# Two-layer graph network with residual layer norms: raw engine programs, ring-of-three buffers, split-precision matmuls and a software pipeline over 32 batches

A Trainium2 kernel in raw Bass, reviewed for correctness before it was run.

## The reference

~~~python
import numpy as np
import jax
import jax.numpy as jnp
def _softmax(x, axis=-1):
    return jax.nn.softmax(x, axis=axis)
def _gelu(x):
    return jax.nn.gelu(x, approximate=True)
def _silu(x):
    return jax.nn.silu(x)
def _sigmoid(x):
    return jax.nn.sigmoid(x)
def _layernorm(x, axis=-1, eps=1e-05):
    m = jnp.mean(x, axis=axis, keepdims=True)
    v = jnp.var(x, axis=axis, keepdims=True)
    return (x - m) / jnp.sqrt(v + eps)
def _scatter_add(tgt, idx, src, axis=0):
    return tgt.at[idx].add(src)
def _segment_sum(src, seg, n):
    return jax.ops.segment_sum(src, seg, n)
kernel_name = 'mk_adj_resnorm_d2_adj_r2_fbef66'
def setup_inputs(seed: int=0):
    np.random.seed(seed)
    _w = jnp.asarray
    def _rec_inputs():
        import jax
        import jax.numpy as jnp
        _gk = jax.random.key(seed)
        x = -0.0003929 + 0.9999 * jax.random.normal(jax.random.fold_in(_gk, 1), (32, 256, 256), jnp.float32)
        _a = jax.random.bernoulli(jax.random.fold_in(_gk, 2), 0.0078125, (256, 256))
        _a = jnp.logical_or(_a, jnp.eye(256, dtype=bool))
        _af = _a.astype(jnp.float32)
        _af = _af * jax.random.uniform(jax.random.fold_in(_gk, 3), (256, 256), jnp.float32, 0.05, 1)
        adj = _af
        return (x, adj)
    x, adj = _rec_inputs()
    def _L0_gnn_setup():
        import jax, jax.numpy as jnp
        import numpy as np
        B, N, D, O = (8, 2048, 256, 256)
        key = jax.random.key(seed)
        k1, k2, k3, k4 = jax.random.split(key, 4)
        x = jax.random.normal(k1, (B, N, D), dtype=jnp.float32)
        adj = jax.random.uniform(k2, (N, N), dtype=jnp.float32)
        weight = jax.random.normal(k3, (D, O), dtype=jnp.float32) * 0.02
        bias = jax.random.normal(k4, (O,), dtype=jnp.float32) * 0.02
        return {'x': x, 'adj': adj, 'weight': weight, 'bias': bias}
    _L0_gnn_all = _L0_gnn_setup()
    _L0_gnn_in = {k: v for k, v in _L0_gnn_all.items() if k in ('weight', 'bias')}
    del _L0_gnn_all
    def _L1_gnn_setup():
        import jax, jax.numpy as jnp
        import numpy as np
        B, N, D = (8, 1024, 256)
        key = jax.random.key(seed)
        k1, k2, k3, k4, k5 = jax.random.split(key, 5)
        neuron_states = jax.random.normal(k1, (B, N, D), dtype=jnp.float32)
        adjacency = jax.random.randint(k2, (N, N), 0, 2).astype(jnp.float32)
        scale = 1.0 / np.sqrt(D)
        Wq = jax.random.normal(k3, (D, D), dtype=jnp.float32) * scale
        Wk = jax.random.normal(k4, (D, D), dtype=jnp.float32) * scale
        Wv = jax.random.normal(k5, (D, D), dtype=jnp.float32) * scale
        return {'neuron_states': neuron_states, 'adjacency': adjacency, 'Wq': Wq, 'Wk': Wk, 'Wv': Wv}
    _L1_gnn_all = _L1_gnn_setup()
    _L1_gnn_in = {k: v for k, v in _L1_gnn_all.items() if k in ('Wq', 'Wk', 'Wv')}
    del _L1_gnn_all
    return {'x': x, 'adj': adj, 'L0_gnn_weight': _L0_gnn_in['weight'], 'L0_gnn_bias': _L0_gnn_in['bias'], 'L1_gnn_Wq': _L1_gnn_in['Wq'], 'L1_gnn_Wk': _L1_gnn_in['Wk'], 'L1_gnn_Wv': _L1_gnn_in['Wv']}
def reference(x, adj, L0_gnn_weight, L0_gnn_bias, L1_gnn_Wq, L1_gnn_Wk, L1_gnn_Wv):
    import jax
    import jax.numpy as jnp
    def _L0_gnn_ref(x, adj, weight, bias):
        import jax, jax.numpy as jnp
        import numpy as np
        B, N, D, O = (8, 2048, 256, 256)
        y = jnp.einsum('nm,bmd->bnd', adj, x)
        out = jnp.einsum('bnd,do->bno', y, weight) + bias
        return out
    def _L1_gnn_ref(neuron_states, adjacency, Wq, Wk, Wv):
        import jax, jax.numpy as jnp
        import numpy as np
        B, N, D = (8, 1024, 256)
        q = jnp.einsum('bnd,ed->bne', neuron_states, Wq)
        k = jnp.einsum('bnd,ed->bne', neuron_states, Wk)
        v = jnp.einsum('bnd,ed->bne', neuron_states, Wv)
        rel = jnp.einsum('bnd,bmd->bnm', q, k)
        rel = adjacency.T[None, :, :] * rel
        rel = rel / jnp.linalg.norm(rel, axis=2, keepdims=True)
        return jnp.einsum('bnm,bmd->bnd', rel, v)
    x = _layernorm(x + _L0_gnn_ref(x, adj, L0_gnn_weight, L0_gnn_bias), axis=-1)
    x = _layernorm(x + _L1_gnn_ref(x, adj, L1_gnn_Wq, L1_gnn_Wk, L1_gnn_Wv), axis=-1)
    return x
_drawn_inputs = setup_inputs
def setup_inputs(seed=0):
    import zlib
    import numpy as np
    out = dict(_drawn_inputs(seed))
    spreads = {}
    factors = {}
    for name, (base, spread) in spreads.items():
        noise = np.random.default_rng([zlib.crc32(name.encode()), seed]).standard_normal(out[name].shape)
        drawn = base * np.exp(spread * noise) if base else spread * noise
        out[name] = jnp.asarray(drawn.astype(out[name].dtype))
    for name, factor in factors.items():
        out[name] = (out[name] * factor).astype(out[name].dtype)
    return out
~~~

## The kernel

A first version; none has passed the check yet.

The kernel runs both graph layers and both residual layer norms for 32 batches in one launch. All weights stay in SBUF, and Wq and Wk are folded into one matrix A = WqᵀWk. Each large product is made of three float32r matmul groups on a high and a low part, which keeps nearly fp32 accuracy. Five hand-synchronised engine programs work on batches at different lags over three buffer slots and eight PSUM banks, with the head and tail peeled off a runtime loop.

~~~python
from contextlib import ExitStack
import concourse.bass as bass
from concourse import mybir
P = 128
EPS = 1e-5
RING = 3
ALU = mybir.AluOpType
ACT = mybir.ActivationFunctionType
F32 = mybir.dt.float32
F32R = mybir.dt.float32r
def gnn_two_layers(nc, x, adj, w, bias, wq, wk, wv, out):
    B, N, D = x.shape
    T = N // P
    C = D // P
    assert T == 2 and C == 2 and N == D
    LAST_LAG = 3
    FIRST_TURN = 2
    END_TURN = (B - 1) // RING
    PEELED_HEAD = range(0, RING * FIRST_TURN)
    PEELED_TAIL = range(RING * END_TURN, B + LAST_LAG)
    class Batch:
        def __init__(self, turn, k, lag):
            self.b = RING * turn + (k - lag)
            self.slot = (k - lag) % RING
            self.uses = turn + (k - lag) // RING
            self.fixed = isinstance(turn, int)
            self.runs = not self.fixed or 0 <= self.b < B
            self.bank_reused = not self.fixed or self.b >= 1
            self.slot_reused = not self.fixed or self.b >= RING
            self.first = self.fixed and self.b == 0
    with ExitStack() as ctx:
        def sb(name, shape, dt=F32):
            return ctx.enter_context(nc.sbuf_tensor(name, shape, dt))
        def bank(name):
            return ctx.enter_context(nc.psum_tensor(name, [P, 2, 256], F32))
        def sem(name):
            return ctx.enter_context(nc.semaphore(name))
        def ring(name, shape, dt=F32):
            return [sb(f"{name}{i}", shape, dt) for i in range(RING)]
        ident = sb("ident", [P, P])
        eps = sb("eps", [P, 1])
        adj_in = sb("adj_in", [P, T, N])
        w_in = sb("w_in", [P, C, D])
        wq_in = sb("wq_in", [P, C, D])
        wk_in = sb("wk_in", [P, C, D])
        wv_in = sb("wv_in", [P, C, D])
        bias_in = sb("bias_in", [P, T, D])
        adjT = sb("adjT", [P, T, N])
        adjT_h, adjT_l = sb("adjT_h", [P, T, N], F32R), sb("adjT_l", [P, T, N], F32R)
        w_h, w_l = sb("w_h", [P, C, D], F32R), sb("w_l", [P, C, D], F32R)
        a_h, a_l = sb("a_h", [P, C, D], F32R), sb("a_l", [P, C, D], F32R)
        wvT_h, wvT_l = sb("wvT_h", [P, C, D], F32R), sb("wvT_l", [P, C, D], F32R)
        x_in = ring("x_in", [P, T, D])
        x_h, x_l = ring("x_h", [P, T, D], F32R), ring("x_l", [P, T, D], F32R)
        xb = ring("xb", [P, T, D])
        yT_h, yT_l = ring("yT_h", [P, C, N], F32R), ring("yT_l", [P, C, N], F32R)
        r = ring("r", [P, T, D])
        x1 = ring("x1", [P, T, D])
        x1T_h, x1T_l = ring("x1T_h", [P, C, N], F32R), ring("x1T_l", [P, C, N], F32R)
        gT_h, gT_l = ring("gT_h", [P, C, N], F32R), ring("gT_l", [P, C, N], F32R)
        v_h, v_l = ring("v_h", [P, T, D], F32R), ring("v_l", [P, T, D], F32R)
        s = ring("s", [P, T, N])
        s_sq = ring("s_sq", [P, T, N])
        sT_h, sT_l = ring("sT_h", [P, T, N], F32R), ring("sT_l", [P, T, N], F32R)
        r2 = ring("r2", [P, T, D])
        x2 = ring("x2", [P, T, D])
        st1, st2 = ring("st1", [P, T, 6]), ring("st2", [P, T, 6])
        mv1, mv2 = ring("mv1", [P, T, 2]), ring("mv2", [P, T, 2])
        std1, std2 = ring("std1", [P, T]), ring("std2", [P, T])
        rstd1, rstd2 = ring("rstd1", [P, T]), ring("rstd2", [P, T])
        shift1, shift2 = ring("shift1", [P, T]), ring("shift2", [P, T])
        ssq, norm, inv_norm = ring("ssq", [P, T]), ring("norm", [P, T]), ring("inv_norm", [P, T])
        ps_y, ps_h, ps_x1T, ps_g = bank("ps_y"), bank("ps_h"), bank("ps_x1T"), bank("ps_g")
        ps_v, ps_rel, ps_sT, ps_o = bank("ps_v"), bank("ps_rel"), bank("ps_sT"), bank("ps_o")
        adj_loaded, w_loaded, bias_loaded = sem("adj_loaded"), sem("w_loaded"), sem("bias_loaded")
        wqk_loaded, wv_loaded = sem("wqk_loaded"), sem("wv_loaded")
        x_loaded = [sem(f"x_loaded{i}") for i in range(RING)]
        stored = [sem(f"stored{i}") for i in range(RING)]
        ident_zeroed, ident_ready, eps_ready = sem("ident_zeroed"), sem("ident_ready"), sem("eps_ready")
        adjT_done, adjT_h_ready, adjT_ready = sem("adjT_done"), sem("adjT_h_ready"), sem("adjT_ready")
        w_h_ready, w_ready = sem("w_h_ready"), sem("w_ready")
        a_done, a_h_ready, a_ready = sem("a_done"), sem("a_h_ready"), sem("a_ready")
        wvT_done, wvT_h_ready, wvT_ready = sem("wvT_done"), sem("wvT_h_ready"), sem("wvT_ready")
        y_done, h_done, x1T_done, g_done = sem("y_done"), sem("h_done"), sem("x1T_done"), sem("g_done")
        v_done, rel_done, sT_done, o_done = sem("v_done"), sem("rel_done"), sem("sT_done"), sem("o_done")
        x_h_ready, x_l_ready = sem("x_h_ready"), sem("x_l_ready")
        yT_h_ready, yT_l_ready = sem("yT_h_ready"), sem("yT_l_ready")
        x1T_h_ready, x1T_l_ready = sem("x1T_h_ready"), sem("x1T_l_ready")
        gT_h_ready, gT_l_ready = sem("gT_h_ready"), sem("gT_l_ready")
        v_h_ready, v_l_ready = sem("v_h_ready"), sem("v_l_ready")
        sT_h_ready, sT_l_ready = sem("sT_h_ready"), sem("sT_l_ready")
        xb_ready, r_ready, s_ready, ssq_ready = sem("xb_ready"), sem("r_ready"), sem("s_ready"), sem("ssq_ready")
        norm_ready, inv_norm_ready = sem("norm_ready"), sem("inv_norm_ready")
        r2_halves, x1_ready, x2_halves = sem("r2_halves"), sem("x1_ready"), sem("x2_halves")
        st1_halves, st2_halves, mv1_ready, mv2_ready = sem("st1_halves"), sem("st2_halves"), sem("mv1_ready"), sem("mv2_ready")
        std1_ready, std2_ready, rstd1_ready, rstd2_ready = sem("std1_ready"), sem("std2_ready"), sem("rstd1_ready"), sem("rstd2_ready")
        shift1_ready, shift2_ready = sem("shift1_ready"), sem("shift2_ready")
        x_v = x.rearrange("b (p t) d -> b p t d", t=T)
        out_v = out.rearrange("b (p t) d -> b p t d", t=T)
        block = ctx.enter_context(nc.Block())
        @block.sync
        def _(sp):
            sp.dma_start(adj_in[:], adj.rearrange("(p t) m -> p t m", t=T)).then_inc(adj_loaded, 16)
            def load_x(turn, k):
                b = Batch(turn, k, -2)
                if b.runs:
                    if b.slot_reused:
                        sp.wait_ge(x_h_ready, b.b - RING + 1)
                        sp.wait_ge(x_l_ready, b.b - RING + 1)
                        sp.wait_ge(xb_ready, b.b - RING + 1)
                    sp.dma_start(x_in[b.slot][:], x_v[b.b]).then_inc(x_loaded[b.slot], 16)
            def store(turn, k):
                b = Batch(turn, k, 3)
                if b.runs:
                    sp.wait_ge(x2_halves, 2 * b.b + 2)
                    sp.dma_start(out_v[b.b], x2[b.slot][:]).then_inc(stored[b.slot], 16)
            load_x(-1, 1)
            sp.dma_start(w_in[:], w.rearrange("(c p) o -> p c o", p=P)).then_inc(w_loaded, 16)
            load_x(-1, 2)
            sp.dma_start(wq_in[:], wq.rearrange("(p c) d -> p c d", c=C)).then_inc(wqk_loaded, 16)
            sp.dma_start(wk_in[:], wk.rearrange("(p c) d -> p c d", c=C)).then_inc(wqk_loaded, 16)
            sp.dma_start(wv_in[:], wv.rearrange("(c p) d -> p c d", p=P)).then_inc(wv_loaded, 16)
            for i in PEELED_HEAD:
                load_x(i // RING, i % RING)
                store(i // RING, i % RING)
            with sp.Fori(FIRST_TURN, END_TURN) as turn:
                for k in range(RING):
                    load_x(turn, k)
                    store(turn, k)
            for i in PEELED_TAIL:
                load_x(i // RING, i % RING)
                store(i // RING, i % RING)
            for slot in range(RING):
                sp.wait_ge(stored[slot], 16 * len(range(slot, B, RING)))
        @block.tensor
        def _(pe):
            def product(bank_, stat_h, stat_l, mov_h, mov_l, wait_hi, wait_lo):
                wait_hi()
                for j in range(2):
                    cut = slice(j * P, (j + 1) * P)
                    for c in range(2):
                        nc.tensor.matmul(bank_[:, j], stat_h[:, c, cut], mov_h[:, c], start=(c == 0), stop=False)
                    if j == 0:
                        wait_lo()
                    for c in range(2):
                        nc.tensor.matmul(bank_[:, j], stat_h[:, c, cut], mov_l[:, c], start=False, stop=False)
                    for c in range(2):
                        last = nc.tensor.matmul(bank_[:, j], stat_l[:, c, cut], mov_h[:, c], start=False, stop=(c == 1))
                return last
            def step(turn, k):
                b = Batch(turn, k, 0)
                if b.runs:
                    if b.bank_reused:
                        pe.wait_ge(yT_l_ready, b.b)
                    product(ps_y, x_h[b.slot], x_l[b.slot], adjT_h, adjT_l,
                            lambda: pe.wait_ge(x_h_ready, b.b + 1),
                            lambda: pe.wait_ge(x_l_ready, b.b + 1)).then_inc(y_done, 1)
                b = Batch(turn, k, 1)
                if b.runs:
                    pe.wait_ge(x1_ready, b.b + 1)
                    if b.bank_reused:
                        pe.wait_ge(x1T_l_ready, b.b)
                    for c in range(C):
                        for t in range(T):
                            last = nc.tensor.transpose(ps_x1T[:, c, t * P:(t + 1) * P],
                                                       x1[b.slot][:, t, c * P:(c + 1) * P], ident[:])
                    last.then_inc(x1T_done, 1)
                b = Batch(turn, k, 2)
                if b.runs:
                    if b.bank_reused:
                        pe.wait_ge(s_ready, b.b)
                    product(ps_rel, gT_h[b.slot], gT_l[b.slot], x1T_h[b.slot], x1T_l[b.slot],
                            lambda: pe.wait_ge(gT_h_ready, b.b + 1),
                            lambda: pe.wait_ge(gT_l_ready, b.b + 1)).then_inc(rel_done, 1)
                b = Batch(turn, k, 0)
                if b.runs:
                    if b.first:
                        pe.wait_ge(w_ready, 1)
                    if b.bank_reused:
                        pe.wait_ge(r_ready, b.b)
                    product(ps_h, yT_h[b.slot], yT_l[b.slot], w_h, w_l,
                            lambda: pe.wait_ge(yT_h_ready, b.b + 1),
                            lambda: pe.wait_ge(yT_l_ready, b.b + 1)).then_inc(h_done, 1)
                b = Batch(turn, k, 2)
                if b.runs:
                    pe.wait_ge(s_ready, b.b + 1)
                    if b.bank_reused:
                        pe.wait_ge(sT_l_ready, b.b)
                    for u in range(T):
                        for t in range(T):
                            last = nc.tensor.transpose(ps_sT[:, u, t * P:(t + 1) * P],
                                                       s[b.slot][:, t, u * P:(u + 1) * P], ident[:])
                    last.then_inc(sT_done, 1)
                b = Batch(turn, k, 1)
                if b.runs:
                    if b.bank_reused:
                        pe.wait_ge(gT_l_ready, b.b)
                    product(ps_g, a_h, a_l, x1T_h[b.slot], x1T_l[b.slot],
                            lambda: pe.wait_ge(x1T_h_ready, b.b + 1),
                            lambda: pe.wait_ge(x1T_l_ready, b.b + 1)).then_inc(g_done, 1)
                    if b.bank_reused:
                        pe.wait_ge(v_l_ready, b.b)
                    product(ps_v, x1T_h[b.slot], x1T_l[b.slot], wvT_h, wvT_l,
                            lambda: pe.wait_ge(x1T_h_ready, b.b + 1),
                            lambda: pe.wait_ge(x1T_l_ready, b.b + 1)).then_inc(v_done, 1)
                b = Batch(turn, k, 2)
                if b.runs:
                    pe.wait_ge(v_l_ready, b.b + 1)
                    if b.bank_reused:
                        pe.wait_ge(r2_halves, 2 * b.b)
                    product(ps_o, sT_h[b.slot], sT_l[b.slot], v_h[b.slot], v_l[b.slot],
                            lambda: pe.wait_ge(sT_h_ready, b.b + 1),
                            lambda: pe.wait_ge(sT_l_ready, b.b + 1)).then_inc(o_done, 1)
            pe.wait_ge(ident_ready, 1)
            pe.wait_ge(adj_loaded, 16)
            for u in range(T):
                for t in range(T):
                    last = nc.tensor.transpose(ps_sT[:, u, t * P:(t + 1) * P],
                                               adj_in[:, t, u::T], ident[:])
            last.then_inc(adjT_done, 1)
            pe.wait_ge(adjT_ready, 1)
            step(0, 0)
            pe.wait_ge(wqk_loaded, 32)
            for j in range(C):
                for c in range(C):
                    last = nc.tensor.matmul(ps_g[:, j], wq_in[:, c, j * P:(j + 1) * P], wk_in[:, c],
                                            start=(c == 0), stop=(c == C - 1))
            last.then_inc(a_done, 1)
            pe.wait_ge(wv_loaded, 16)
            for c in range(C):
                for e in range(C):
                    last = nc.tensor.transpose(ps_v[:, c, e * P:(e + 1) * P],
                                               wv_in[:, e, c * P:(c + 1) * P], ident[:])
            last.then_inc(wvT_done, 1)
            pe.wait_ge(a_ready, 1)
            pe.wait_ge(wvT_ready, 1)
            for i in PEELED_HEAD[1:]:
                step(i // RING, i % RING)
            with pe.Fori(FIRST_TURN, END_TURN) as turn:
                for k in range(RING):
                    step(turn, k)
            for i in PEELED_TAIL:
                step(i // RING, i % RING)
        @block.scalar
        def _(act):
            def step(turn, k):
                b = Batch(turn, k, 0)
                if b.runs:
                    act.wait_ge(y_done, b.b + 1)
                    if b.slot_reused:
                        act.wait_ge(h_done, b.b - RING + 1)
                    nc.scalar.copy(yT_h[b.slot][:], ps_y[:]).then_inc(yT_h_ready, 1)
                b = Batch(turn, k, 1)
                if b.runs:
                    act.wait_ge(x1T_done, b.b + 1)
                    if b.slot_reused:
                        act.wait_ge(rel_done, b.b - RING + 1)
                    nc.scalar.copy(x1T_h[b.slot][:], ps_x1T[:]).then_inc(x1T_h_ready, 1)
                b = Batch(turn, k, 3)
                if b.runs:
                    act.wait_ge(mv2_ready, 2 * b.b + 2)
                    nc.scalar.activation(std2[b.slot][:], mv2[b.slot][:, :, 1], ACT.Sqrt,
                                         bias=eps[:, 0:1]).then_inc(std2_ready, 1)
                b = Batch(turn, k, -1)
                if b.runs:
                    act.wait_ge(x_loaded[b.slot], 16 * b.uses + 16)
                    if b.slot_reused:
                        act.wait_ge(y_done, b.b - RING + 1)
                    nc.scalar.copy(x_h[b.slot][:], x_in[b.slot][:]).then_inc(x_h_ready, 1)
                b = Batch(turn, k, 2)
                if b.runs:
                    act.wait_ge(s_ready, b.b + 1)
                    for t in range(T):
                        last = nc.scalar.activation(s_sq[b.slot][:, t], s[b.slot][:, t], ACT.Square,
                                                    accum_out=ssq[b.slot][:, t:t + 1])
                    last.then_inc(ssq_ready, 1)
                    act.wait_ge(sT_done, b.b + 1)
                    if b.slot_reused:
                        act.wait_ge(o_done, b.b - RING + 1)
                    nc.scalar.copy(sT_h[b.slot][:], ps_sT[:]).then_inc(sT_h_ready, 1)
                    act.wait_ge(ssq_ready, b.b + 1)
                    nc.scalar.activation(norm[b.slot][:], ssq[b.slot][:], ACT.Sqrt).then_inc(norm_ready, 1)
                b = Batch(turn, k, 1)
                if b.runs:
                    act.wait_ge(g_done, b.b + 1)
                    if b.slot_reused:
                        act.wait_ge(rel_done, b.b - RING + 1)
                    nc.scalar.copy(gT_h[b.slot][:], ps_g[:]).then_inc(gT_h_ready, 1)
                b = Batch(turn, k, 0)
                if b.runs:
                    if b.first:
                        act.wait_ge(eps_ready, 1)
                    act.wait_ge(mv1_ready, 2 * b.b + 2)
                    nc.scalar.activation(std1[b.slot][:], mv1[b.slot][:, :, 1], ACT.Sqrt,
                                         bias=eps[:, 0:1]).then_inc(std1_ready, 1)
                b = Batch(turn, k, 1)
                if b.runs:
                    act.wait_ge(v_done, b.b + 1)
                    if b.slot_reused:
                        act.wait_ge(o_done, b.b - RING + 1)
                    nc.scalar.copy(v_h[b.slot][:], ps_v[:]).then_inc(v_h_ready, 1)
                b = Batch(turn, k, 0)
                if b.runs:
                    act.wait_ge(shift1_ready, b.b + 1)
                    if b.slot_reused:
                        act.wait_ge(r2_halves, 2 * (b.b - RING) + 2)
                    for t in range(T):
                        last = nc.scalar.activation(x1[b.slot][:, t], r[b.slot][:, t], ACT.Identity,
                                                    bias=shift1[b.slot][:, t:t + 1],
                                                    scale=rstd1[b.slot][:, t:t + 1])
                    last.then_inc(x1_ready, 1)
            act.dma_start(bias_in[:], bias.partition_broadcast(P).rearrange("p (a d) -> p a d", a=1)
                          .to_broadcast([P, T, D])).then_inc(bias_loaded, 16)
            act.wait_ge(adjT_done, 1)
            nc.scalar.copy(adjT_h[:], ps_sT[:]).then_inc(adjT_h_ready, 1)
            step(-1, 2)
            act.wait_ge(w_loaded, 16)
            nc.scalar.copy(w_h[:], w_in[:]).then_inc(w_h_ready, 1)
            step(0, 0)
            act.wait_ge(a_done, 1)
            nc.scalar.copy(a_h[:], ps_g[:]).then_inc(a_h_ready, 1)
            act.wait_ge(wvT_done, 1)
            nc.scalar.copy(wvT_h[:], ps_v[:]).then_inc(wvT_h_ready, 1)
            for i in PEELED_HEAD[1:]:
                step(i // RING, i % RING)
            with act.Fori(FIRST_TURN, END_TURN) as turn:
                for k in range(RING):
                    step(turn, k)
            for i in PEELED_TAIL:
                step(i // RING, i % RING)
        @block.vector
        def _(dve):
            def lo_part(dst, value, hi):
                return nc.vector.tensor_tensor(dst[:], value[:], hi[:].bitcast(F32), ALU.subtract)
            def step(turn, k):
                b = Batch(turn, k, 3)
                if b.runs:
                    dve.wait_ge(o_done, b.b + 1)
                    dve.wait_ge(inv_norm_ready, b.b + 1)
                    if b.slot_reused:
                        dve.wait_ge(x2_halves, 2 * (b.b - RING) + 2)
                    for t in range(T):
                        nc.vector.scalar_tensor_tensor(r2[b.slot][:, t], ps_o[:, t], inv_norm[b.slot][:, t:t + 1],
                                                       x1[b.slot][:, t], ALU.mult, ALU.add).then_inc(r2_halves, 1)
                    for t in range(T):
                        dve.wait_ge(r2_halves, 2 * b.b + 1 + t)
                        nc.vector.bn_stats(st2[b.slot][:, t], r2[b.slot][:, t]).then_inc(st2_halves, 1)
                    dve.wait_ge(st2_halves, 2 * b.b + 2)
                b = Batch(turn, k, 0)
                if b.runs:
                    dve.wait_ge(yT_h_ready, b.b + 1)
                    if b.slot_reused:
                        dve.wait_ge(h_done, b.b - RING + 1)
                    lo_part(yT_l[b.slot], ps_y, yT_h[b.slot]).then_inc(yT_l_ready, 1)
                b = Batch(turn, k, 3)
                if b.runs:
                    for t in range(T):
                        nc.vector.bn_aggr(mv2[b.slot][:, t], st2[b.slot][:, t]).then_inc(mv2_ready, 1)
                b = Batch(turn, k, 1)
                if b.runs:
                    dve.wait_ge(x1T_h_ready, b.b + 1)
                    if b.slot_reused:
                        dve.wait_ge(rel_done, b.b - RING + 1)
                    lo_part(x1T_l[b.slot], ps_x1T, x1T_h[b.slot]).then_inc(x1T_l_ready, 1)
                b = Batch(turn, k, 3)
                if b.runs:
                    dve.wait_ge(std2_ready, b.b + 1)
                    nc.vector.reciprocal(rstd2[b.slot][:], std2[b.slot][:]).then_inc(rstd2_ready, 1)
                    dve.wait_ge(rstd2_ready, b.b + 1)
                    nc.vector.scalar_tensor_tensor(shift2[b.slot][:], mv2[b.slot][:, :, 0], -1.0, rstd2[b.slot][:],
                                                   ALU.mult, ALU.mult).then_inc(shift2_ready, 1)
                b = Batch(turn, k, 2)
                if b.runs:
                    dve.wait_ge(rel_done, b.b + 1)
                    if b.slot_reused:
                        dve.wait_ge(sT_done, b.b - RING + 1)
                        dve.wait_ge(ssq_ready, b.b - RING + 1)
                    nc.vector.tensor_tensor(s[b.slot][:], ps_rel[:], adjT[:], ALU.mult).then_inc(s_ready, 1)
                    dve.wait_ge(v_h_ready, b.b + 1)
                    if b.slot_reused:
                        dve.wait_ge(o_done, b.b - RING + 1)
                    lo_part(v_l[b.slot], ps_v, v_h[b.slot]).then_inc(v_l_ready, 1)
                b = Batch(turn, k, 0)
                if b.runs:
                    dve.wait_ge(h_done, b.b + 1)
                    dve.wait_ge(xb_ready, b.b + 1)
                    if b.slot_reused:
                        dve.wait_ge(x1_ready, b.b - RING + 1)
                    nc.vector.tensor_tensor(r[b.slot][:], ps_h[:], xb[b.slot][:], ALU.add).then_inc(r_ready, 1)
                b = Batch(turn, k, 2)
                if b.runs:
                    dve.wait_ge(sT_h_ready, b.b + 1)
                    if b.slot_reused:
                        dve.wait_ge(o_done, b.b - RING + 1)
                    lo_part(sT_l[b.slot], ps_sT, sT_h[b.slot]).then_inc(sT_l_ready, 1)
                b = Batch(turn, k, 0)
                if b.runs:
                    dve.wait_ge(r_ready, b.b + 1)
                    for t in range(T):
                        nc.vector.bn_stats(st1[b.slot][:, t], r[b.slot][:, t]).then_inc(st1_halves, 1)
                    dve.wait_ge(st1_halves, 2 * b.b + 2)
                b = Batch(turn, k, 2)
                if b.runs:
                    dve.wait_ge(norm_ready, b.b + 1)
                    nc.vector.reciprocal(inv_norm[b.slot][:], norm[b.slot][:]).then_inc(inv_norm_ready, 1)
                b = Batch(turn, k, 0)
                if b.runs:
                    for t in range(T):
                        nc.vector.bn_aggr(mv1[b.slot][:, t], st1[b.slot][:, t]).then_inc(mv1_ready, 1)
                b = Batch(turn, k, 1)
                if b.runs:
                    dve.wait_ge(gT_h_ready, b.b + 1)
                    if b.slot_reused:
                        dve.wait_ge(rel_done, b.b - RING + 1)
                    lo_part(gT_l[b.slot], ps_g, gT_h[b.slot]).then_inc(gT_l_ready, 1)
                b = Batch(turn, k, 0)
                if b.runs:
                    dve.wait_ge(std1_ready, b.b + 1)
                    nc.vector.reciprocal(rstd1[b.slot][:], std1[b.slot][:]).then_inc(rstd1_ready, 1)
                    dve.wait_ge(rstd1_ready, b.b + 1)
                    nc.vector.scalar_tensor_tensor(shift1[b.slot][:], mv1[b.slot][:, :, 0], -1.0, rstd1[b.slot][:],
                                                   ALU.mult, ALU.mult).then_inc(shift1_ready, 1)
            nc.vector.memset(eps[:], EPS).then_inc(eps_ready, 1)
            dve.wait_ge(adjT_h_ready, 1)
            lo_part(adjT_l, ps_sT, adjT_h).then_inc(adjT_ready, 1)
            nc.vector.tensor_copy(adjT[:], ps_sT[:]).then_inc(adjT_ready, 1)
            dve.wait_ge(w_h_ready, 1)
            lo_part(w_l, w_in, w_h).then_inc(w_ready, 1)
            step(0, 0)
            dve.wait_ge(a_h_ready, 1)
            lo_part(a_l, ps_g, a_h).then_inc(a_ready, 1)
            dve.wait_ge(wvT_h_ready, 1)
            lo_part(wvT_l, ps_v, wvT_h).then_inc(wvT_ready, 1)
            for i in PEELED_HEAD[1:]:
                step(i // RING, i % RING)
            with dve.Fori(FIRST_TURN, END_TURN) as turn:
                for k in range(RING):
                    step(turn, k)
            for i in PEELED_TAIL:
                step(i // RING, i % RING)
        @block.gpsimd
        def _(pool):
            def step(turn, k):
                b = Batch(turn, k, -1)
                if b.runs:
                    pool.wait_ge(x_h_ready, b.b + 1)
                    if b.slot_reused:
                        pool.wait_ge(y_done, b.b - RING + 1)
                    nc.gpsimd.tensor_tensor(x_l[b.slot][:], x_in[b.slot][:], x_h[b.slot][:].bitcast(F32),
                                            ALU.subtract).then_inc(x_l_ready, 1)
                    if b.slot_reused:
                        pool.wait_ge(r_ready, b.b - RING + 1)
                b = Batch(turn, k, 3)
                if b.runs:
                    pool.wait_ge(shift2_ready, b.b + 1)
                    if b.slot_reused:
                        pool.wait_ge(stored[b.slot], 16 * b.uses)
                b = Batch(turn, k, -1)
                if b.runs:
                    nc.gpsimd.tensor_tensor(xb[b.slot][:], x_in[b.slot][:], bias_in[:], ALU.add).then_inc(xb_ready, 1)
                b = Batch(turn, k, 3)
                if b.runs:
                    for t in range(T):
                        nc.gpsimd.tensor_scalar(x2[b.slot][:, t], r2[b.slot][:, t], rstd2[b.slot][:, t:t + 1],
                                                shift2[b.slot][:, t:t + 1], ALU.mult, ALU.add).then_inc(x2_halves, 1)
            nc.gpsimd.memset(ident[:], 0.0).then_inc(ident_zeroed, 1)
            pool.wait_ge(ident_zeroed, 1)
            nc.gpsimd.affine_select(out=ident[:], in_=ident[:], compare_op=ALU.not_equal, fill=1.0, base=0,
                                    pattern=[[-1, P]], channel_multiplier=1).then_inc(ident_ready, 1)
            pool.wait_ge(bias_loaded, 16)
            step(-1, 2)
            for i in PEELED_HEAD:
                step(i // RING, i % RING)
            with pool.Fori(FIRST_TURN, END_TURN) as turn:
                for k in range(RING):
                    step(turn, k)
            for i in PEELED_TAIL:
                step(i // RING, i % RING)
_INS = ["x", "adj", "L0_gnn_weight", "L0_gnn_bias", "L1_gnn_Wq", "L1_gnn_Wk", "L1_gnn_Wv"]
_OUTS = [((32, 256, 256), "float32")]
def kernel(**inputs):
    import numpy as _np
    import concourse.bacc as _bacc
    from concourse import mybir as _mybir
    from concourse.bass_utils import run_bass_kernel_spmd as _run
    nc = _bacc.Bacc("TRN2", target_bir_lowering=False, num_devices=1)
    arrays, args = {}, []
    for name in _INS:
        a = _np.ascontiguousarray(inputs[name])
        arrays[f"in_{name}_dram"] = a
        args.append(nc.dram_tensor(f"in_{name}_dram", a.shape, _mybir.dt.from_np(a.dtype), kind="ExternalInput").ap())
    for i, (shape, dtype) in enumerate(_OUTS):
        dt = _mybir.dt.from_np(_np.dtype(dtype))
        args.append(nc.dram_tensor(f"out_{i}_dram", shape, dt, kind="ExternalOutput").ap())
    gnn_two_layers(nc, *args)
    got = _run(nc, [arrays], core_ids=[0])
    return got.results[0]["out_0_dram"]
~~~

## The check

The check is the build for the chip, then a run in the instruction-level simulator with its race detector on. The run must end, and the outputs must be finite and agree with the reference within bounds. The ways it can end:

A. it passes
B. a data race: two accesses to the same memory (SBUF, PSUM or DRAM) that nothing orders, a PSUM bank conflict among them
C. a semaphore race: a wait that different increments can meet, or an increment or clear that is not ordered with a wait and can change what the wait sees
D. deadlock or hang: instructions wait on each other for ever, whether the build finds the cycle, the simulator stops, or the run times out
E. NaN or inf turns up in an output or on the way
F. wrong values: finite, but they differ from the reference by more than the check allows
G. a read of memory that was never written or still holds another tile's data, or an access out of bounds
H. the build refuses the kernel: no space, an operand or instruction that the hardware rules do not allow, or a check of the builder such as low-precision accumulation
I. the chip stops the program with an error

## The review, before the run

**Space.** There are 20 rings of three 2 KiB tiles (120 KiB), plus about 30 KiB of constants and split weights. That is near 151 KiB per partition, below the usable 208 KiB. Eight `[P, 2, 256]` fp32 banks fill PSUM exactly. About 65 semaphores are used.

**Layout.** `x_v` puts node 2p+t at (p, t). The `adj_in[:, t, u::T]` transposes give adjT[q, u, tP+p] = adj[2p+t, 2q+u].
- The columns of `ps_y` are therefore in tP+p order, and `ps_h[:, j]` returns to (p, t), which matches `xb`.
- `ps_rel` times `adjT` is rel[n,m]·adj[m,n], as the reference asks.
- `a_h`, `wvT`, `sT` and `ps_o` contract over matching indices. `wq_in` and `wk_in` share one row order.

**Loop bounds.** The head is steps 0–5, the loop covers turns 2–9 (steps 6–29), and the tail is 30–34. The smallest batch in the loop is 6−3=3, so taking `slot_reused` as true there is right. The largest load is 3·9+2+2=31, and the last store, at step 34, is batch 31. `uses` equals floor(b/3) for every lag. The final `stored` waits are 11, 11 and 10 stores.

**PSUM.** Each bank is rewritten only after its last reader: `yT_l_ready`, `x1T_l_ready`, `gT_l_ready`, `v_l_ready` and `sT_l_ready` at b, `r_ready` and `s_ready` at b, `r2_halves` at 2b. The low-part read waits for the ScalarE copy, so the two never read one bank together. In `product`, half j=0 ends before j=1 issues its `start`. That clears written-bits but not data.

**Rings.**
- `x_in` reload waits for all three readers.
- `x_h` and `x_l` wait on `y_done`, and `xb` on `r_ready`.
- `x1` waits on `r2_halves`; its transposes were already covered by `x1T_done`.
- `x1T` and `gT` wait on `rel_done`. The g and v products of that batch precede it on TensorE.
- `v` and `sT` wait on `o_done`, `r2` on `x2_halves`, and `x2` on `stored`.
- Small statistics tiles are covered transitively. For example, `mv1` of b−3 is last read before `shift1_ready`, then `x1_ready`, which VectorE awaits before the next `r`.

**Same-engine reads.** `r`, `r2`, `st1`, `st2`, `rstd1`, `rstd2`, `ssq` and `inv_norm` all have explicit self-waits. An exception is `adjT`: `tensor_copy(adjT[:], ps_sT[:])` makes `adjT_ready` 2, but only 1 is ever awaited.
- The later `w_l` instruction raises `w_ready`. TensorE awaits that before h(0), and VectorE awaits `h_done` before it uses `adjT`.
- The rewrite of `ps_sT` waits for `s_ready`, which comes later on VectorE.
- Both orders hold because VectorE is a FIFO. The `last.then_inc` pairs on ScalarE use the same property.

**Semaphores.** Each has one incrementing engine or DMA queue. `wqk_loaded` is shared by two DMAs but awaited only at their total, 32. Each `x_loaded` or `stored` slot has one DMA in flight at a time.

**Deadlock.** Within step i, y → `yT_h` → `yT_l` → h, and rel → s → sT → `sT_h` → `sT_l` → o. `mv1` precedes `gT_l` on VectorE, so `std1` can proceed. v(i−1) needs `v_l`(i−2) from VectorE's step i, which depends only on the previous step's `v_h`. GpSimd's `xb`(i+1) waits for shift2(i−3), whose chain does not need it. No cycle was found, in setup either.

**Numerics.** Only the low×low term is dropped. Means and variances are population ones. Each norm has a nonzero diagonal weight, and an exactly zero row is not expected. No tile is read unwritten.

**Least trust.** The `adjT` copy depends on implied in-order completion. Next are the builder's rules: float32r output from GpSimd in `x_l`, and register-valued waits in `Fori`. Nothing seen contradicts them.

Chances: A 66%, B 8%, C 4%, D 3%, E 2%, F 4%, G 1%, H 11%, I 1%.
Forecast: A.

## The result

The version passed the check.

## Why

The version built, ran to its end and agreed with the reference. No earlier try and no run with a part left out is shown, so what follows is read from the code, and every slip named is not run.

**Loop bounds.** Inside `Fori` the `Batch` class takes `runs`, `bank_reused` and `slot_reused` as true without testing them. The loop covers steps 6 to 29. The largest lag gives batch 6−3=3, the first batch for which `slot_reused` is true. The earliest load gives 29+2=31, the last batch.

Both ends fit with nothing to spare. With `FIRST_TURN = 1`, step 3 would treat batch 0 as a reuse and wait for `x2_halves` at 2·(0−3)+2=−4. With 31 batches, `END_TURN` would still be 10 and step 29 would load batch 31, which does not exist. The assert does not test B.

**Two groups in one bank.** Both halves of a product share a bank, and each opens with `start=(c == 0)`. The Trainium skill's page "PSUM — Partial Sum Buffer" says that such a first matmul clears the written-bits of the whole bank in the quadrants it writes, while the data stays.

`product` finishes all six matmuls of j=0 before j=1 starts. Running the high×high matmuls of both halves first would let j=1 clear the bits of j=0, whose next matmul would overwrite instead of add.

**Bank readers.** ScalarE copies a bank to the high part and VectorE then subtracts from the same bank. `dve.wait_ge(yT_h_ready, b.b + 1)` and its counterparts keep the two apart. TensorE waits for the later reader, as in `pe.wait_ge(yT_l_ready, b.b)`. For `ps_v`, waiting on `v_h_ready` instead of `v_l_ready` would let the next product write while VectorE still reads.

**Rings.** A high part has two kinds of reader, TensorE and the engine that computes the low part. One wait covers both.
- `act.wait_ge(h_done, b.b - RING + 1)` suffices for `yT_h`, because that product had waited for `yT_l_ready`.
- For `x1T_h`, `rel_done` suffices, because rel(b) runs one step after g(b) and v(b) on TensorE.
- `rstd2` and `shift2` are protected from GpSimd by the `x2_halves` wait before `r2`.

**The untested second increment.** `adjT_ready` reaches 2 and only 1 is awaited. Of the two tiles VectorE writes there, TensorE needs only `adjT_l`.
- The `adjT` copy reads `ps_sT`. The first rewrite of that bank, at batch 0, waits for `s_ready` at 1.
- That increment comes from a VectorE multiply placed after the copy and after the whole `w_l` chain. The same multiply is the first reader of `adjT`.

**Liveness.** VectorE issues `bn_aggr` into `mv1` before it waits for `gT_h_ready`. On ScalarE the `gT_h` copy precedes `std1`, and neither order needs the other engine's later instruction. GpSimd's `xb` for batch i+1 follows shift2 of batch i−3, which VectorE issues in step i. Batch i+1 needs `xb` only in step i+1.

**Numbers.** Each split product keeps three of four terms and drops only low×low. The row norm cannot lack a diagonal weight, because the adjacency is joined with the identity and scaled by at least 0.05.

**Not settled.** The error margin is not shown. Nor does the pass tell which waits are spare and which are needed.

## On a chip

The Trainium skill's page "ScalarE: Activation LUTs" gives `Sqrt` a loose table budget (58 ULP measured on [1,2)). Its page "VectorE: DVE Perf Modes" warns that program order alone does not make an adjacent same-engine read-after-write safe; the code puts waits at such places, and the `adjT` copy has other VectorE instructions before its reader. How float32r rounding compares between chip and simulator is not shown.

## The review in hindsight

The forecast was right. What decided it was the work with numbers: the loop's smallest batch, "6−3=3", and largest load, "3·9+2+2=31", then most rings matched with the semaphore of their last reader, including readers covered only through another wait. The `yT` rings (`h_done`) and the `s` ring (`sT_done`, `ssq_ready`) were not named.

The place of least trust, the `adjT` copy, was followed to both of its ends, its first reader and the first rewrite of `ps_sT`, rather than called a race because `adjT_ready` is awaited at 1 only.

Two other points were thin. "which depends only on the previous step's `v_h`" is too strong: on VectorE `v_l` also sits behind the `s` multiply and so behind rel of the same batch. The conclusion stands, since TensorE issues that product earlier in the step.

The loop bounds were found correct, but the review did not say that both ends are exact or that the assert leaves B unguarded.

The 11% for H rested on float32r output from GpSimd and on register-valued waits. The build accepted both.

## What to carry to other kernels

When a runtime loop drops the guards that its peeled steps keep, compute the smallest and largest index that each lag yields in the loop and compare them with each guard. When two accumulation groups share a PSUM bank, check that the first ends before the second's opening matmul, since that clears the bits of the whole bank in the quadrants it writes. For each reused slot, list every reader and show that the waits before the write cover them all, directly, through a wait that the signalling engine made before its signal, or through that engine's in-order completion.
